# A change to a kernel

A Trainium2 kernel in raw Bass. Each change is traced through the code before it is run; then its result is given, and at the end why.

## The inputs

The reference program's inputs, by name, type and shape:

~~~text
dense_ctx: float32 [512, 16]
ids: int32 [512, 32]
tbl_0: float32 [1000, 16]
tbl_1: float32 [1250, 16]
tbl_2: float32 [1000, 16]
tbl_3: float32 [125000, 16]
tbl_4: float32 [1000, 16]
tbl_5: float32 [1000, 16]
tbl_6: float32 [125000, 16]
tbl_7: float32 [12500, 16]
tbl_8: float32 [1250, 16]
tbl_9: float32 [1000, 16]
tbl_10: float32 [12500, 16]
tbl_11: float32 [125000, 16]
tbl_12: float32 [1000, 16]
tbl_13: float32 [12500, 16]
tbl_14: float32 [12500, 16]
tbl_15: float32 [12500, 16]
tbl_16: float32 [12500, 16]
tbl_17: float32 [1250, 16]
tbl_18: float32 [1000, 16]
tbl_19: float32 [1250, 16]
tbl_20: float32 [1000, 16]
tbl_21: float32 [1250, 16]
tbl_22: float32 [125000, 16]
tbl_23: float32 [1000, 16]
tbl_24: float32 [1000, 16]
tbl_25: float32 [1000, 16]
tbl_26: float32 [1250, 16]
tbl_27: float32 [12500, 16]
tbl_28: float32 [12500, 16]
tbl_29: float32 [12500, 16]
tbl_30: float32 [1250, 16]
tbl_31: float32 [125000, 16]
W_top1: float32 [272, 512]
b_top1: float32 [512]
W_top2: float32 [512, 256]
b_top2: float32 [256]
W_top3: float32 [256, 1]
L0_rec_W0: float32 [128, 1024]
L0_rec_b0: float32 [128]
L0_rec_W1: float32 [128, 2048]
L0_rec_b1: float32 [128]
L0_rec_W2: float32 [128, 2048]
L0_rec_b2: float32 [128]
~~~

## The kernel

This version passes the check below. Parts that the changes do not touch are left out, as marked.

~~~python
from contextlib import ExitStack
from dataclasses import dataclass
import concourse.bass as bass
from concourse import mybir
P = 128
FIELDS, EMBED, BATCH = 32, 16, 512
HALF = 64
ROWS = 32
CHUNKS = BATCH // ROWS
N = ROWS * EMBED
GATHERS = FIELDS * ROWS // P
GROUP = 4
TILES = FIELDS * HALF // P
GROUPS = TILES // GROUP
ROT = FIELDS // 2
# ... lines 16 to 22 stand in the diff
I32 = mybir.dt.int32
U32 = mybir.dt.uint32
ALU = mybir.AluOpType
ACT = mybir.ActivationFunctionType
AX = mybir.AxisListType
assert N == 512 and TILES == 16 and GROUPS == 4
@dataclass(frozen=True)
class Pair:
    layer: int
# ... lines 32 to 35 left out
    by: str
    count: int
    split: int
@dataclass(frozen=True)
class Step:
    layer: int
    chunk: int
    k: int
    group: int
    pairs: tuple
    def by(self, *engines):
# ... lines 47 to 92 stand in the diff
        def psum(name):
            return ctx.enter_context(nc.psum_tensor(name, [P, N], F32))
        def sem(name):
            return ctx.enter_context(nc.semaphore(name))
        x_dram = nc.dram_tensor("x_scratch", (CHUNKS, 2 * FIELDS, N), F32, kind="Internal").ap()
        idx = sb("idx", [P, CHUNKS * GATHERS], I32)
        row0 = sb("row0", [P, CHUNKS * GATHERS], I32)
        rows_all = sb("rows_all", [P, CHUNKS * GATHERS], I32)
# ... lines 101 to 107 stand in the diff
        z = sb("z", [P, Z_SLOTS, GROUP, N])
        z_high = sb("z_high", [P, PAIR_SLOTS, 2, N], F32R)
        z_low = sb("z_low", [P, PAIR_SLOTS, 2, N], F32R)
        zl_full = sb("zl_full", [P, N])
        zl_high = sb("zl_high", [P, N], F32R)
        zl_parts = sb("zl_parts", [P, N], F32R)
        w_direct = sb("w_direct", [P, 2 * TILES, P])
        w_high = sb("w_high", [P, GROUP, P], F32R)
        w_low = sb("w_low", [P, GROUP, P], F32R)
        wl_high = sb("wl_high", [P, P], F32R)
        wl_parts = sb("wl_parts", [P, P], F32R)
        columns = sb("columns", [P, 11])
        bias, bt1, bt2, wt3 = columns[:, 0:3], columns[:, 3:7], columns[:, 7:9], columns[:, 9:11]
        kept01 = sb("kept01", [P, 2, N])
        kept2 = sb("kept2", [P, N])
        sum01 = sb("sum01", [P, BATCH])
        sum2 = sb("sum2", [P, BATCH])
        dense_rows = sb("dense_rows", [P, BATCH // P, COPIES, EMBED])
        dense_high = sb("dense_high", [COPIES * EMBED, BATCH], F32R)
        dense_parts = sb("dense_parts", [COPIES * EMBED, BATCH], F32R)
        result = sb("result", [P, BATCH // P])
        wt1_high = sb("wt1_high", [P, 2, N], F32R)
        wt1_low = sb("wt1_low", [P, 2, N], F32R)
        wd_high = sb("wd_high", [COPIES * EMBED, N], F32R)
        wd_parts = sb("wd_parts", [COPIES * EMBED, N], F32R)
        wt2_high = sb("wt2_high", [P, 2 * N], F32R)
# ... lines 134 to 139 stand in the diff
        wt2 = flat(x_pair[:, 0, 8:10, :])
        wd = x_pair[0:COPIES * EMBED, 0, 10, :]
        sum01_high, sum01_low = zl_high[:], zl_parts[:]
        sum2_high, sum2_low = z_high[:, 0, 0], z_low[:, 0, 0]
        hid1_high, hid1_low = [parts[:, 1:3].rearrange("p s i n -> p (s i) n") for parts in (z_high, z_low)]
        acc = [psum("acc0"), psum("acc1"), psum("acc2")]
        h1 = psum("h1")
        h2 = [psum("h2_even"), psum("h2_odd")]
        x_bank = psum("x_bank")
        spare = psum("spare")
# ... lines 150 to 155 stand in the diff
        rows_made = sem("rows_made")
        sym_made, w_rounded, w_ready = sem("sym_made"), sem("w_rounded"), sem("w_ready")
# ... lines 158 to 168 stand in the diff
        h_ready = [sem("h1_ready"), sem("h2_ready")]
        kept_out = [sem("kept0_out"), sem("kept1_out"), sem("kept2_out")]
        sum01_made, sum2_made = sem("sum01_made"), sem("sum2_made")
        top1_done, hid1_made, hid1_rounded, hid1_ready = (sem("top1_done"), sem("hid1_made"), sem("hid1_rounded"),
                                                          sem("hid1_ready"))
        top2_done, hid2_ready, top3_done = sem("top2_done"), sem("hid2_ready"), sem("top3_done")
        top_rounded, top_split, sum_rounded, sum_split = (sem("top_rounded"), sem("top_split"), sem("sum_rounded"),
                                                          sem("sum_split"))
        half_result, result_ready, out_stored = sem("half_result"), sem("result_ready"), sem("out_stored")
        def slot_of(pair):
            return pair.split % PAIR_SLOTS
        def products_of(pair):
# ... lines 181 to 245 stand in the diff
        @block.gpsimd
        def _(pool):
            def gather(c, j):
                rows = rows_all[:, c * GATHERS + j:c * GATHERS + j + 1]
                pool.indirect_dma_start(
                    gathered[:, c % X_SLOTS, j, :], None, table,
                    bass.IndirectOffsetOnAxis(ap=rows.bitcast(U32), axis=0),
                ).then_inc(gather_done[c % X_SLOTS], 16)
            pool.wait_ge(rows_made, 1)
# ... lines 255 to 273 stand in the diff
            nc.vector.tensor_tensor(rows_all[:], idx[:], row0[:], ALU.add).then_inc(rows_made, 1)
            dve.wait_ge(w0_here, 16)
            nc.vector.tensor_tensor(flat(w_sym), flat(w0[:, 0:GROUP]), flat(w0[:, GROUP:2 * GROUP]),
                                    ALU.add).then_inc(sym_made, 1)
            dve.wait_ge(w_rounded, 1)
            nc.vector.tensor_tensor(flat(w_low[:]), flat(w_sym), flat(w_high[:]).bitcast(F32),
                                    ALU.subtract).then_inc(w_ready, 1)
            dve.wait_ge(small_here, 16 * SMALL)
            dve.wait_ge(w_rounded, 2)
            nc.vector.scalar_tensor_tensor(out=wl_parts[:], in0=wl_high[:].bitcast(F32), scalar=signs[:, 1:2],
                                           in1=w0[:, 2 * GROUP], op0=ALU.mult, op1=ALU.add).then_inc(w_ready, 1)
            def free_slot(step):
                if step.group < Z_SLOTS:
                    return
                before = BY_GROUP[step.group - Z_SLOTS]
                for by, left in (("tensor", direct_used), ("pool", low_pool), ("vector", low_dve)):
                    pairs = before.by(by)
                    if pairs:
                        dve.wait_ge(left, pairs[-1].count + 1)
            def products0(step):
                dve.wait_ge(x0_here, X0_LOADS * 16 * step.chunk)
                nc.vector.tensor_tensor(z[:, step.group % Z_SLOTS], x_rep[:].unsqueeze(1).to_broadcast([P, GROUP, N]),
                                        x_rot[:], ALU.mult).then_inc(z_made, 1)
# ... lines 297 to 307 stand in the diff
                                            x_pair[:, chunk % 2, GROUP * k + first:GROUP * k + end, :],
                                            ALU.mult).then_inc(z_made if end == GROUP else first_made, 1)
            def low_part(pair):
                dve.wait_ge(high_made, pair.split + 1)
                nc.vector.tensor_tensor(z_low[:, slot_of(pair)], products_of(pair),
                                        z_high[:, slot_of(pair)].bitcast(F32), ALU.subtract).then_inc(low_dve, 1)
            def square_parts(chunk):
                dve.wait_ge(last_high, chunk + 1)
                nc.vector.scalar_tensor_tensor(out=zl_parts[:], in0=zl_high[:].bitcast(F32), scalar=signs[:, 0:1],
                                               in1=zl_full[:], op0=ALU.mult, op1=ALU.add).then_inc(last_parts, 1)
# ... lines 318 to 352 stand in the diff
            dve.wait_ge(top_rounded, 1)
            nc.vector.scalar_tensor_tensor(out=wd_parts[:], in0=wd_high[:].bitcast(F32),
                                           scalar=signs[0:COPIES * EMBED, 3:4],
                                           in1=wd, op0=ALU.mult, op1=ALU.add).then_inc(top_split, 1)
            split_top(top_rounded, 2, wt1, wt1_high[:], wt1_low[:], top_split)
            split_top(sum_rounded, 1, sum01[:], sum01_high, sum01_low, top_split)
            split_top(top_rounded, 3, wt2, wt2_high[:], wt2_low[:], top_split)
            sum_components(CHUNKS - 1, kept2[:], sum2, kept_out[2], sum2_made)
            split_top(sum_rounded, 2, sum2[:], sum2_high, sum2_low, sum_split)
            for m in range(4):
                split_top(hid1_rounded, m + 1, hid1[:, m, :], hid1_high[:, m, :], hid1_low[:, m, :], hid1_ready)
            dve.wait_ge(top3_done, 1)
            nc.vector.tensor_copy(result[:], out_bank[0][:, 0:BATCH // P]).then_inc(half_result, 1)
            dve.wait_ge(half_result, 1)
            nc.vector.tensor_tensor(result[:], out_bank[1][:, 0:BATCH // P], result[:],
# ... lines 368 to 373 stand in the diff
            for dst, src in smalls:
# ... lines 375 to 385 stand in the diff
                nc.scalar.activation(z_high[:, slot_of(pair)], products_of(pair), ACT.Copy).then_inc(high_made, 1)
            def squares(chunk):
                if chunk:
# ... lines 389 to 396 stand in the diff
                rows = slice(None) if half is None else slice(HALF * half, HALF * (half + 1))
# ... lines 398 to 404 stand in the diff
                if layer == 2:
                    if chunk:
                        act.wait_ge(sum2_made, chunk)
                    relu(kept2[:], 2).then_inc(kept_out[2], 1)
                    return
                if layer == 0:
                    if chunk:
                        wait_made(act, STEPS[1, chunk - 1, GROUPS - 1])
                    if chunk >= 2:
                        act.wait_ge(sum01_made, chunk - 1)
                elif chunk >= 2:
                    wait_made(act, STEPS[2, chunk - 2, GROUPS - 1])
                h = h1 if layer == 0 else h2[chunk % 2]
                relu(h[0:HALF, :], layer, 1)
                relu(h[HALF:P, :], layer, 1).then_inc(h_ready[layer], 1)
                relu(kept01[HALF * layer:HALF * (layer + 1), chunk % 2], layer, 0).then_inc(kept_out[layer], 1)
# ... lines 421 to 451 stand in the diff
            act.wait_ge(sum01_made, CHUNKS)
            nc.scalar.activation(sum01_high, sum01[:], ACT.Copy).then_inc(sum_rounded, 1)
            layer_out(2, CHUNKS - 1)
            act.wait_ge(sum2_made, CHUNKS)
            nc.scalar.activation(sum2_high, sum2[:], ACT.Copy).then_inc(sum_rounded, 1)
            for m in range(4):
                act.wait_ge(top1_done, m + 1)
                nc.scalar.activation(hid1[:, m, :], top_bank[m][:], ACT.Relu,
                                     bias=bt1[:, m:m + 1]).then_inc(hid1_made, 1)
                act.wait_ge(hid1_made, m + 1)
                nc.scalar.activation(hid1_high[:, m, :], hid1[:, m, :], ACT.Copy).then_inc(hid1_rounded, 1)
            for m in range(2):
                act.wait_ge(top2_done, m + 1)
# ... lines 465 to 476 stand in the diff
            def unsplit(pair, step):
# ... lines 478 to 484 stand in the diff
                first = TILES * (pair.layer - 1) + GROUP * pair.k + 2 * pair.i
                for i in range(2):
                    op = nc.tensor.matmul(acc[pair.layer][:], w_direct[:, first + i], products_of(pair)[:, i],
                                          start=i == 0 and pair is OPENS[pair.layer, pair.chunk],
                                          stop=i == 1 and pair is CLOSES[pair.layer, pair.chunk])
                op.then_inc(direct_used, 1)
            def split(pair):
                open_bank(pair)
                slot = slot_of(pair)
                pe.wait_ge(low_dve if pair.by == "vector" else low_pool, pair.count + 1)
                for part, (w, zs) in enumerate(((w_high, z_high), (w_low, z_high), (w_high, z_low))):
                    for i in range(2):
                        op = nc.tensor.matmul(acc[0][:], w[:, 2 * pair.i + i], zs[:, slot, i],
                                              start=part == i == 0 and pair is OPENS[pair.layer, pair.chunk],
                                              stop=part == 2 and i == 1 and pair is CLOSES[pair.layer, pair.chunk])
                    if pair.i == 1 and part == 0:
                        pe.wait_ge(last_parts, pair.chunk + 1)
                        nc.tensor.matmul(acc[0][:], wl_parts[:], zl_parts[:], start=False, stop=False)
                op.then_inc(pairs_used, 1)
            def three_products(bank, w, cols, x, start, stop):
# ... lines 505 to 533 stand in the diff
                cols = slice(m * P, (m + 1) * P)
                nc.tensor.matmul(top_bank[m][:], wd_parts[:, cols], dense_parts[:], start=True, stop=False)
                three_products(top_bank[m], (wt1_high[:, 0], wt1_low[:, 0]), cols, (sum01_high, sum01_low),
                               False, False)
            pe.wait_ge(sum_split, 1)
            for m in range(4):
                three_products(top_bank[m], (wt1_high[:, 1], wt1_low[:, 1]), slice(m * P, (m + 1) * P),
                               (sum2_high, sum2_low), False, True).then_inc(top1_done, 1)
            pe.wait_ge(top_split, 4)
            for k in range(4):
                pe.wait_ge(hid1_ready, k + 1)
                for m in range(2):
                    first = k * 2 * P + m * P
                    op = three_products(acc[m], (wt2_high, wt2_low), slice(first, first + P),
# ... lines 548 to 550 left out
            for k in range(2):
                pe.wait_ge(hid2_ready, k + 1)
                for m in range(4):
                    rows = hid2[:, k, :].rearrange("p (b m) -> p m b", m=4)[:, m, :]
                    op = nc.tensor.matmul(out_bank[k][:, m:m + 1], rows, wt3[:, k:k + 1], start=True, stop=True)
            op.then_inc(top3_done, 1)
def kernel(**inputs):
    import concourse.bacc as bacc
    import numpy as np
    from concourse.bass_utils import run_bass_kernel_spmd
# ... lines 561 to 567 stand in the diff
    signs[2 * EMBED:COPIES * EMBED, 2] = -1.0
    signs[1 * EMBED:2 * EMBED, 3] = -1.0
    arrays = {
# ... lines 571 to 576 stand in the diff
    }
    w0 = np.asarray(inputs["L0_rec_W0"]).reshape(P, FIELDS, FIELDS)
    f = np.arange(FIELDS)[:, None, None]
    other = (f + 1 + np.arange(ROT).reshape(1, GROUP, GROUP).transpose(0, 2, 1)) % FIELDS
    tall = w0[:, other, f].copy()
    tall[:, :, GROUP - 1, GROUP - 1] = 0.0
    square = np.zeros((P, FIELDS, GROUP, 1), np.float32)
    square[:, :, 0:3, 0] = w0[:, f[:, :, 0], f[:, :, 0]]
    arrays["W0"] = np.concatenate([w0[:, f, other], tall, square], axis=3).transpose(1, 2, 3, 0).reshape(P, -1)
    for i in (1, 2):
        w = np.asarray(inputs[f"L0_rec_W{i}"]).reshape(P, 2, TILES, HALF)
        arrays[f"W{i}"] = w.transpose(1, 3, 2, 0).reshape(P, -1)
    for name in ("W_top1", "W_top2"):
        arrays[name] = np.asarray(inputs[name])
    per_row = [inputs[name] for name in ("L0_rec_b0", "L0_rec_b1", "L0_rec_b2", "b_top1", "b_top2", "W_top3")]
    arrays["columns"] = np.concatenate([np.asarray(a).reshape(-1, P) for a in per_row], axis=0).T
    arrays = {f"in_{name}": np.ascontiguousarray(a) for name, a in arrays.items()}
    nc = bacc.Bacc("TRN2", target_bir_lowering=False, num_devices=1)
# ... lines 595 to 600 stand in the diff
~~~

## The check

Each version is built for the chip and then run in the instruction-level simulator with its race detector on. The run must end, and the outputs must be finite and agree with the reference within bounds. A version can fail by a data race, a semaphore race, a deadlock, NaN or inf, wrong values, a read of memory that it has not written, or a refusal by the build. The simulator fills memory that was never written with NaN and refuses most reads of bytes that still belong to an earlier tile. The race detector takes semaphore waits and drains, with what follows from them, as order. Queue order serves between TensorE's matmuls and transposes, except in the row-tile case below; on another engine it does not order a compute instruction's write after an earlier compute instruction's read, whatever the distance. It also counts as data races, when nothing orders them, two engines on one PSUM bank and 32-partition quadrant, reads included; two matmuls from different row tiles of one tiling mode into one bank and quadrant; and two Pool instructions in which different Q7 cores both read or both write the same 16 partitions, the cores being counted from each operand's start partition. A wait on an engine's compute instruction covers its earlier compute instructions. Most reads of SBUF or PSUM bytes last written under another tensor's name are refused, padding included.

## Change 1, to the kernel above

~~~diff
--- before.py
+++ after.py
@@ -16,7 +16,7 @@
 COPIES = 3
 Z_SLOTS, PAIR_SLOTS, X_SLOTS = 5, 3, 4
 X0_LOADS, SMALL, TOPS = GROUP + 1, 2, COPIES + 2
-BUSY = 12
+BUSY, BUSY_FROM = 24, 4
 AHEAD = 3
 F32 = mybir.dt.float32
 F32R = mybir.dt.float32r
@@ -47,46 +47,45 @@
         return [pair for pair in self.pairs if pair.by in engines]
 TURN = ((1, 0), (2, 0), (1, 1), (2, 1), (0, 0), (1, 2), (1, 3), (2, 2), (2, 3))
 OF = {0: 1, 1: 0, 2: -1}
-def hands(c, layer, k):
-    if layer == 0:
-        return ("vector", "vector") if c < 0 else ("pool", "pool")
-    return "tensor", "tensor"
+FIRST = ([(1, 0, k) for k in range(GROUPS)] + [(2, 0, 0), (0, 1, 0)] + [(2, 0, k) for k in range(1, GROUPS)]
+         + [(1, 1, 0), (1, 1, 1), (0, 2, 0), (1, 1, 2), (1, 1, 3)])
+def hands(layer, chunk):
+    return ("pool", "pool") if layer == 0 and chunk else ("tensor", "tensor")
 def plan():
     counts = {"group": 0, "tensor": 0, "vector": 0, "pool": 0, "split": 0}
-    def step(c, layer, chunk, k):
+    def step(layer, chunk, k):
         pairs = []
-        for i, by in enumerate(hands(c, layer, k)):
+        for i, by in enumerate(hands(layer, chunk)):
             pairs.append(Pair(layer, chunk, k, i, counts["group"], by, counts[by], counts["split"]))
             counts[by] += 1
             counts["split"] += by != "tensor"
         counts["group"] += 1
         return Step(layer, chunk, k, pairs[0].group, tuple(pairs))
-    start = step(-1, 0, 0, 0)
-    iterations = [[step(c, layer, c + OF[layer], k) for layer, k in TURN if 0 <= c + OF[layer] < CHUNKS]
-                  for c in range(CHUNKS + 1)]
-    return start, iterations
+    start = step(0, 0, 0)
+    order = FIRST + [(layer, c + OF[layer], k) for c in range(2, CHUNKS + 1) for layer, k in TURN
+                     if c + OF[layer] < CHUNKS]
+    return start, [step(*of) for of in order]
 START, PLAN = plan()
-STEPS = {(step.layer, step.chunk, step.k): step for steps in PLAN for step in steps} | {(0, 0, 0): START}
+STEPS = {(step.layer, step.chunk, step.k): step for step in PLAN} | {(0, 0, 0): START}
 BY_GROUP = {step.group: step for step in STEPS.values()}
+PLACE = {(step.layer, step.chunk, step.k): n for n, step in enumerate(PLAN)}
+RELU2, SUM01, SUM2 = 3, 1, 4
 def behind():
-    places = [(c, n) for c, steps in enumerate(PLAN) for n in range(len(steps))]
-    due = {place: [] for place in [*places, "left"]}
-    for at, (c, n) in enumerate(places):
-        for pair in PLAN[c][n].by("vector", "pool"):
-            after = at + (2 if pair.layer == 0 else 1)
-            due[places[after] if after < len(places) else "left"].append(pair)
+    due = {n: [] for n in range(len(PLAN) + 2)}
+    for n, step in enumerate(PLAN):
+        for pair in step.by("vector", "pool"):
+            due[n + (2 if pair.layer == 0 else 1)].append(pair)
     return due
 BEHIND = behind()
 ORDER = list(START.pairs)
-for c, steps in enumerate(PLAN):
-    for n, step in enumerate(steps):
-        ORDER += step.by("tensor") + BEHIND[c, n]
-ORDER += BEHIND["left"]
+for n, step in enumerate(PLAN):
+    ORDER += step.by("tensor") + BEHIND[n]
 OPENS = {(pair.layer, pair.chunk): pair for pair in reversed(ORDER)}
 CLOSES = {(pair.layer, pair.chunk): pair for pair in ORDER}
+assert not BEHIND[len(PLAN)] and not BEHIND[len(PLAN) + 1]
 def flat(tiles):
     return tiles.rearrange("p t o -> p (t o)")
-def dlrm_tower(nc, idx_in, row0_in, ident_in, signs_in, columns_in, table, dense, w0_in, w12_in, w_top1, w_top2, out):
+def dlrm_tower(nc, idx_in, row0_in, ident_in, sel_in, signs_in, columns_in, table, dense, w0_in, w12_in, w_top1, w_top2, out):
     with ExitStack() as ctx:
         def sb(name, shape, dt=F32):
             return ctx.enter_context(nc.sbuf_tensor(name, shape, dt))
@@ -101,7 +100,6 @@
         ident = sb("ident", [P, P])
         signs = sb("signs", [P, 4])
         gathered = sb("gathered", [P, X_SLOTS, GATHERS, EMBED])
-        x_t = sb("x_t", [P, 2, P])
         x_pair = sb("x_pair", [P, 2, TILES, N])
         x_rep = sb("x_rep", [P, N])
         x_rot = sb("x_rot", [P, GROUP, N])
@@ -134,6 +132,8 @@
         wt2_low = sb("wt2_low", [P, 2 * N], F32R)
         w0 = z[:, 2].rearrange("p t n -> p (t n)")[:, 0:(2 * GROUP + 1) * P].rearrange("p (t o) -> p t o", o=P)
         w_sym = z[:, 3].rearrange("p t n -> p (t n)")[:, 0:GROUP * P].rearrange("p (t o) -> p t o", o=P)
+        x_first = x_rot[0:FIELDS, 0, :]
+        sel = x_rot[0:FIELDS, 1:3].rearrange("p t n -> p (t n)")[:, 0:X0_LOADS * P].rearrange("p (t o) -> p t o", o=P)
         hid1 = x_pair[:, 0, 0:4, :]
         hid2 = x_pair[:, 0, 4:6, :]
         wt1 = x_pair[:, 0, 6:8, :]
@@ -150,6 +150,7 @@
         dense_bank = spare
         out_bank = [acc[2], h1]
         top_bank = [h1, h2[0], x_bank, spare]
+        rep_bank, rot_bank = x_bank, [acc[1], acc[2], h2[0], h2[1]]
         idx_here, w0_here = sem("idx_here"), sem("w0_here")
         w12_here = [sem("w1_here"), sem("w2_here")]
         ident_here, small_here, top_here = sem("ident_here"), sem("small_here"), sem("top_here")
@@ -158,11 +159,12 @@
         dense_rounded = sem("dense_rounded")
         dense_here, dense_turned, dense_ready = sem("dense_here"), sem("dense_turned"), sem("dense_ready")
         gather_done = [sem(f"gather_{s}") for s in range(X_SLOTS)]
-        x_turned, x_copied, x0_here = sem("x_turned"), sem("x_copied"), sem("x0_here")
+        first_here, sel_here, spread, x0_here = sem("first_here"), sem("sel_here"), sem("spread"), sem("x0_here")
         x_stored = [sem("x_stored_even"), sem("x_stored_odd")]
-        start_here = [sem(f"start_here_{j}") for j in range(GROUP + 1)]
+        first_pair_here = [sem(f"first_pair_here_{k}") for k in range(GROUPS)]
         xp_here = [[sem(f"xp_here_{b}_{k}") for k in range(GROUPS)] for b in range(2)]
-        start_made, z_made, first_made = sem("start_made"), sem("z_made"), sem("first_made")
+        start_made, start_done = sem("start_made"), sem("start_done")
+        z_made, first_made = sem("z_made"), sem("first_made")
         last_made, last_high, last_parts = sem("last_made"), sem("last_high"), sem("last_parts")
         high_made, low_dve, low_pool = sem("high_made"), sem("low_dve"), sem("low_pool")
         pairs_used, direct_used = sem("pairs_used"), sem("direct_used")
@@ -181,65 +183,61 @@
             return z[:, pair.group % Z_SLOTS, 2 * pair.i:2 * pair.i + 2]
         def wait_made(eng, step):
             eng.wait_ge(z_made, step.group)
+        def store_x(eng, c):
+            eng.wait_ge(gather_done[c % X_SLOTS], 16 * GATHERS * (c // X_SLOTS + 1))
+            for half in range(2):
+                rows = x_dram[c, half * FIELDS:(half + 1) * FIELDS, :]
+                eng.dma_start(rows.rearrange("f (q n) -> (f q) n", q=GROUP),
+                              gathered[:, c % X_SLOTS].rearrange("p j e -> p (j e)")).then_inc(x_stored[c % 2], 16)
+        def load_x0(eng, c):
+            eng.wait_ge(x_stored[c % 2], 32 * (c // 2 + 1))
+            x = x_dram[c]
+            eng.dma_start(x_rep[:], x[0:FIELDS].unsqueeze(1).to_broadcast([FIELDS, GROUP, N])).then_inc(x0_here, 16)
+            for j in range(GROUP):
+                rotated = bass.AP(x.tensor, x.offset + (1 + GROUP * j) * N, [[N, FIELDS], [N, GROUP], [1, N]])
+                eng.dma_start(x_rot[:, j, :], rotated).then_inc(x0_here, 16)
         block = ctx.enter_context(nc.Block())
         @block.sync
         def _(sp):
             sp.dma_start(idx[:], idx_in).then_inc(idx_here, 16)
             sp.dma_start(row0[:], row0_in).then_inc(idx_here, 16)
             sp.dma_start(flat(w0), w0_in).then_inc(w0_here, 16)
-            for layer in range(2):
-                sp.dma_start(flat(w_direct[:, layer * TILES:(layer + 1) * TILES]), w12_in[layer]).then_inc(
-                    w12_here[layer], 16)
-            def store_x(c):
-                sp.wait_ge(x_copied, c + 1)
-                for half in range(2):
-                    rows = x_dram[c, half * FIELDS:(half + 1) * FIELDS, :]
-                    sp.dma_start(rows.rearrange("(q j) (e b) -> (j e) q b", j=GATHERS, b=ROWS),
-                                 x_t[:, c % 2].rearrange("p (q b) -> p q b", b=ROWS)).then_inc(x_stored[c % 2], 16)
-            def load_x0(c):
-                sp.wait_ge(x_stored[c % 2], 32 * (c // 2 + 1))
-                x = x_dram[c]
-                here = start_here if c == 0 else [x0_here] * X0_LOADS
-                sp.dma_start(x_rep[:], x[0:FIELDS].unsqueeze(1).to_broadcast([FIELDS, GROUP, N])).then_inc(here[0], 16)
-                for j in range(GROUP):
-                    rotated = bass.AP(x.tensor, x.offset + (1 + GROUP * j) * N, [[N, FIELDS], [N, GROUP], [1, N]])
-                    sp.dma_start(x_rot[:, j, :], rotated).then_inc(here[1 + j], 16)
+            sp.dma_start(flat(w_direct[:, 0:TILES]), w12_in[0]).then_inc(w12_here[0], 16)
             def load_pair(c, k):
                 for a in range(2):
                     rows = x_dram[c, ROT * a + GROUP * k:ROT * a + GROUP * (k + 1), :]
                     sp.dma_start(x_pair[HALF * a:HALF * (a + 1), c % 2, GROUP * k:GROUP * (k + 1), :],
                                  rows.unsqueeze(0).to_broadcast([HALF, GROUP, N])).then_inc(xp_here[c % 2][k], 16)
-            store_x(0)
-            load_x0(0)
-            for k in range(2):
-                load_pair(0, k)
-            store_x(1)
-            sp.wait_ge(start_made, GROUP)
-            sp.wait_ge(last_made, 1)
-            load_x0(1)
-            for k in range(2, GROUPS):
-                load_pair(0, k)
+            sp.wait_ge(gather_done[0], 16 * GATHERS)
+            sp.dma_start(x_first, gathered[:, 0].rearrange("p j e -> p (j e)")).then_inc(first_here, 16)
+            store_x(sp, 0)
+            sp.wait_ge(x_stored[0], 32)
+            x = x_dram[0]
+            for t in range(TILES):
+                both = bass.AP(x.tensor, x.offset + t * N, [[ROT * N, 2], [0, HALF], [1, N]])
+                sp.dma_start(x_pair[:, 0, t, :], both).then_inc(first_pair_here[t // GROUP], 16)
+            sp.dma_start(flat(w_direct[:, TILES:2 * TILES]), w12_in[1]).then_inc(w12_here[1], 16)
+            sp.wait_ge(x_stored[1], 32)
             for k in range(GROUPS):
                 load_pair(1, k)
-            for c, steps in enumerate(PLAN):
-                if c + 2 < CHUNKS:
-                    store_x(c + 2)
-                for step in steps:
-                    if step.layer == 0 and c + 2 < CHUNKS:
-                        wait_made(sp, step)
-                        sp.wait_ge(last_made, c + 2)
-                        load_x0(c + 2)
-                    if step.layer == 2 and c + 1 < CHUNKS:
-                        wait_made(sp, step)
-                        load_pair(c + 1, step.k)
-                if c == CHUNKS - 1:
-                    wait_made(sp, steps[-1])
-                    tops = [(wd[EMBED * i:EMBED * (i + 1)], w_top1[2 * P:, :]) for i in range(COPIES)] + [
-                        (wt1, w_top1[0:2 * P, :].rearrange("(k p) n -> p k n", p=P)),
-                        (wt2.rearrange("p (k n) -> p k n", k=4), w_top2.rearrange("(k p) n -> p k n", p=P))]
-                    assert len(tops) == TOPS
-                    for dst, src in tops:
-                        sp.dma_start(dst, src).then_inc(top_here, 16)
+            for step in PLAN:
+                if step.layer == 1 and step.k == 0 and step.chunk + 2 < CHUNKS:
+                    store_x(sp, step.chunk + 2)
+                if step.layer == 0 and step.chunk + 1 < CHUNKS:
+                    wait_made(sp, step)
+                    sp.wait_ge(last_made, step.chunk + 1)
+                    load_x0(sp, step.chunk + 1)
+                if step.layer == 2 and step.chunk + 2 < CHUNKS:
+                    wait_made(sp, step)
+                    load_pair(step.chunk + 2, step.k)
+            wait_made(sp, STEPS[1, CHUNKS - 1, GROUPS - 1])
+            wait_made(sp, STEPS[2, CHUNKS - 2, GROUPS - 1])
+            tops = [(wd[EMBED * i:EMBED * (i + 1)], w_top1[2 * P:, :]) for i in range(COPIES)] + [
+                (wt1, w_top1[0:2 * P, :].rearrange("(k p) n -> p k n", p=P)),
+                (wt2.rearrange("p (k n) -> p k n", k=4), w_top2.rearrange("(k p) n -> p k n", p=P))]
+            assert len(tops) == TOPS
+            for dst, src in tops:
+                sp.dma_start(dst, src).then_inc(top_here, 16)
             sp.wait_ge(result_ready, 1)
             sp.dma_start(out.rearrange("(p m) o -> p (m o)", p=P), result[:]).then_inc(out_stored, 16)
             sp.wait_ge(out_stored, 16)
@@ -255,19 +253,21 @@
             for c in range(AHEAD):
                 for j in range(GATHERS):
                     gather(c, j)
-            for c, steps in enumerate(PLAN):
-                ahead = c + AHEAD
-                if X_SLOTS <= ahead < CHUNKS:
-                    pool.wait_ge(x_turned, ahead - X_SLOTS + 1)
-                for n, step in enumerate(steps):
-                    for pair in step.by("pool"):
-                        pool.wait_ge(high_made, pair.split + 1)
-                        nc.gpsimd.tensor_tensor(z_low[:, slot_of(pair)], products_of(pair),
-                                                z_high[:, slot_of(pair)].bitcast(F32),
-                                                ALU.subtract).then_inc(low_pool, 1)
-                    if n == 0 and ahead < CHUNKS:
-                        for j in range(GATHERS):
-                            gather(ahead, j)
+            for step in PLAN:
+                for pair in step.by("pool"):
+                    pool.wait_ge(high_made, pair.split + 1)
+                    nc.gpsimd.tensor_tensor(z_low[:, slot_of(pair)], products_of(pair),
+                                            z_high[:, slot_of(pair)].bitcast(F32),
+                                            ALU.subtract).then_inc(low_pool, 1)
+                ahead = step.chunk + AHEAD
+                if step.layer == 1 and step.k == 0 and ahead < CHUNKS:
+                    if ahead >= X_SLOTS:
+                        before = ahead - X_SLOTS
+                        pool.wait_ge(x_stored[before % 2], 32 * (before // 2 + 1))
+                        if before == 0:
+                            pool.wait_ge(first_here, 16)
+                    for j in range(GATHERS):
+                        gather(ahead, j)
         @block.vector
         def _(dve):
             dve.wait_ge(idx_here, 32)
@@ -297,11 +297,14 @@
             def products(step):
                 chunk, k = step.chunk, step.k
                 if step.layer == 1:
-                    dve.wait_ge(xp_here[chunk % 2][k], 32 * (chunk // 2 + 1))
+                    if chunk:
+                        dve.wait_ge(xp_here[chunk % 2][k], 32 * ((chunk + 1) // 2))
+                    else:
+                        dve.wait_ge(first_pair_here[k], 16 * GROUP)
                 if k == 0:
                     dve.wait_ge(h_ready[step.layer - 1], chunk + 1)
                 h = h1 if step.layer == 1 else h2[chunk % 2]
-                runs = ((0, 2), (2, 4)) if step is PLAN[0][0] else ((0, 4),)
+                runs = ((0, 2), (2, 4)) if step is PLAN[0] else ((0, 4),)
                 for first, end in runs:
                     nc.vector.tensor_tensor(z[:, step.group % Z_SLOTS, first:end],
                                             h[:].unsqueeze(1).to_broadcast([P, end - first, N]),
@@ -318,35 +321,29 @@
             def sum_components(chunk, kept, total, ready, made):
                 dve.wait_ge(ready, chunk + 1)
                 nc.vector.tensor_reduce(total[:, chunk * ROWS:(chunk + 1) * ROWS],
-                                        kept.rearrange("p (e b) -> p b e", b=ROWS), AX.X, ALU.add).then_inc(made, 1)
-            dve.wait_ge(start_here[0], 16)
+                                        kept.rearrange("p (b e) -> p b e", b=ROWS), AX.X, ALU.add).then_inc(made, 1)
             for j in range(GROUP):
-                dve.wait_ge(start_here[1 + j], 16)
-                nc.vector.tensor_tensor(z[:, 0, j], x_rep[:], x_rot[:, j, :], ALU.mult).then_inc(start_made, 1)
-            for pair in START.pairs:
-                low_part(pair)
+                dve.wait_ge(spread, j + 2)
+                nc.vector.tensor_tensor(z[:, 0, j], rep_bank[:], rot_bank[j][:], ALU.mult).then_inc(start_made, 1)
             square_parts(0)
-            for c, steps in enumerate(PLAN):
-                for n, step in enumerate(steps):
-                    free_slot(step)
-                    (products if step.layer else products0)(step)
-                    for pair in BEHIND[c, n]:
-                        if pair.by == "vector":
-                            low_part(pair)
-                    if step.layer == 0:
-                        square_parts(step.chunk)
-                    if c >= 1 and n == 2:
-                        sum_components(c - 1, kept01[:, (c - 1) % 2], sum01, kept_out[1], sum01_made)
-                    if c >= 2 and n == 3:
-                        sum_components(c - 2, kept2[:], sum2, kept_out[2], sum2_made)
-                if c == 1:
+            for n, step in enumerate(PLAN):
+                free_slot(step)
+                (products if step.layer else products0)(step)
+                for pair in BEHIND[n]:
+                    if pair.by == "vector":
+                        low_part(pair)
+                if step.layer == 0:
+                    square_parts(step.chunk)
+                for chunk in range(CHUNKS):
+                    if n == PLACE[2, chunk, 0] + SUM01:
+                        sum_components(chunk, kept01[:, chunk % 2], sum01, kept_out[1], sum01_made)
+                    if n == PLACE[2, chunk, GROUPS - 1] + SUM2:
+                        sum_components(chunk, kept2[:], sum2, kept_out[2], sum2_made)
+                if step is STEPS[1, 3, 0]:
                     dve.wait_ge(dense_rounded, 1)
                     nc.vector.scalar_tensor_tensor(
                         out=dense_parts[:], in0=dense_high[:].bitcast(F32), scalar=signs[0:COPIES * EMBED, 2:3],
                         in1=dense_bank[0:COPIES * EMBED, :], op0=ALU.mult, op1=ALU.add).then_inc(dense_ready, 1)
-            for pair in BEHIND["left"]:
-                if pair.by == "vector":
-                    low_part(pair)
             def split_top(rounded, count, full, high, low, done):
                 dve.wait_ge(rounded, count)
                 nc.vector.tensor_tensor(low, full, high.bitcast(F32), ALU.subtract).then_inc(done, 1)
@@ -368,6 +365,7 @@
                                     ALU.add).then_inc(result_ready, 1)
         @block.scalar
         def _(act):
+            act.dma_start(sel, sel_in).then_inc(sel_here, 16)
             act.dma_start(ident[:], ident_in).then_inc(ident_here, 16)
             smalls = [(signs[:], signs_in), (columns[:], columns_in)]
             assert len(smalls) == SMALL
@@ -375,11 +373,6 @@
                 act.dma_start(dst, src).then_inc(small_here, 16)
             for i in range(COPIES):
                 act.dma_start(dense_rows[:, :, i, :], dense.rearrange("(t p) e -> p t e", p=P)).then_inc(dense_here, 16)
-            def copy_x(c):
-                act.wait_ge(x_turned, c + 1)
-                if c >= 2:
-                    act.wait_ge(x_stored[c % 2], 32 * (c // 2))
-                nc.scalar.activation(x_t[:, c % 2], x_bank[:, 0:P], ACT.Copy).then_inc(x_copied, 1)
             def high_part(pair):
                 if pair.split >= PAIR_SLOTS:
                     act.wait_ge(pairs_used, pair.split - PAIR_SLOTS + 1)
@@ -389,8 +382,8 @@
                     act.wait_ge(x0_here, X0_LOADS * 16 * chunk)
                     act.wait_ge(last_parts, chunk)
                 else:
-                    act.wait_ge(start_here[0], 16)
-                nc.scalar.activation(zl_full[:], x_rep[:], ACT.Square).then_inc(last_made, 1)
+                    act.wait_ge(spread, 1)
+                nc.scalar.activation(zl_full[:], x_rep[:] if chunk else rep_bank[:], ACT.Square).then_inc(last_made, 1)
                 act.wait_ge(last_made, chunk + 1)
                 nc.scalar.activation(zl_high[:], zl_full[:], ACT.Copy).then_inc(last_high, 1)
             def relu(dst, layer, half=None):
@@ -398,7 +391,9 @@
                 return nc.scalar.activation(dst, acc[layer][rows, :], ACT.Relu, bias=bias[rows, layer:layer + 1])
             def layer_out(layer, chunk):
                 closes = CLOSES[layer, chunk]
-                if closes.by == "tensor":
+                if closes in START.pairs:
+                    act.wait_ge(start_done, 1)
+                elif closes.by == "tensor":
                     act.wait_ge(direct_used, closes.count + 1)
                 else:
                     act.wait_ge(pairs_used, closes.split + 1)
@@ -421,31 +416,26 @@
             act.wait_ge(sym_made, 1)
             nc.scalar.activation(flat(w_high[:]), flat(w_sym), ACT.Copy).then_inc(w_rounded, 1)
             nc.scalar.activation(wl_high[:], w0[:, 2 * GROUP], ACT.Copy).then_inc(w_rounded, 1)
-            copy_x(0)
             act.wait_ge(small_here, 16 * SMALL)
             squares(0)
-            for pair in START.pairs:
-                act.wait_ge(start_made, 2 * (pair.i + 1))
-                high_part(pair)
-            copy_x(1)
-            act.wait_ge(dense_turned, 1)
-            nc.scalar.activation(dense_high[:], dense_bank[0:COPIES * EMBED, :], ACT.Copy).then_inc(dense_rounded, 1)
-            layer_out(0, 0)
-            for c, steps in enumerate(PLAN):
-                for n, step in enumerate(steps):
-                    if c >= 1 and n == 1:
-                        layer_out(1, c - 1)
-                    if c >= 2 and n == 2:
-                        layer_out(2, c - 2)
-                    if step.layer == 0:
-                        squares(step.chunk)
-                        if c + 2 < CHUNKS:
-                            copy_x(c + 2)
-                    for pair in step.by("vector", "pool"):
-                        wait_made(act, step)
-                        high_part(pair)
-                    if n == len(steps) - 1 and c + 1 < CHUNKS:
-                        layer_out(0, c + 1)
+            for n, step in enumerate(PLAN):
+                if step.layer and step.k == 0:
+                    layer_out(step.layer - 1, step.chunk)
+                    if step is STEPS[1, 0, 0]:
+                        store_x(act, 1)
+                        load_x0(act, 1)
+                for chunk in range(CHUNKS):
+                    if n == PLACE[2, chunk, GROUPS - 1] + RELU2:
+                        layer_out(2, chunk)
+                if step.layer == 0:
+                    squares(step.chunk)
+                for pair in step.by("vector", "pool"):
+                    wait_made(act, step)
+                    high_part(pair)
+                if step is STEPS[1, 2, 0]:
+                    act.wait_ge(dense_turned, 1)
+                    nc.scalar.activation(dense_high[:], dense_bank[0:COPIES * EMBED, :],
+                                         ACT.Copy).then_inc(dense_rounded, 1)
             act.wait_ge(top_here, 16 * TOPS)
             for high, full in ((wd_high, wd), (wt1_high, wt1), (wt2_high, wt2)):
                 nc.scalar.activation(high[:], full, ACT.Copy).then_inc(top_rounded, 1)
@@ -465,12 +455,6 @@
                 nc.scalar.activation(hid2[:, m, :], acc[m][:], ACT.Relu, bias=bt2[:, m:m + 1]).then_inc(hid2_ready, 1)
         @block.tensor
         def _(pe):
-            def turn_x(c):
-                pe.wait_ge(gather_done[c % X_SLOTS], 16 * GATHERS * (c // X_SLOTS + 1))
-                if c:
-                    pe.wait_ge(x_copied, c)
-                nc.tensor.transpose(x_bank[:, 0:P], gathered[:, c % X_SLOTS].rearrange("p j e -> p (j e)"),
-                                    ident[:]).then_inc(x_turned, 1)
             def open_bank(pair):
                 if pair is OPENS[pair.layer, pair.chunk] and pair.chunk:
                     pe.wait_ge(kept_out[pair.layer], pair.chunk)
@@ -478,7 +462,7 @@
                 open_bank(pair)
                 if pair is OPENS[pair.layer, 0]:
                     pe.wait_ge(w12_here[pair.layer - 1], 16)
-                if step is PLAN[0][0] and pair.i == 0:
+                if step is PLAN[0] and pair.i == 0:
                     pe.wait_ge(first_made, 1)
                 else:
                     wait_made(pe, step)
@@ -505,29 +489,40 @@
                 for n, (i, j) in enumerate(((0, 0), (1, 0), (0, 1))):
                     op = nc.tensor.matmul(bank[:], w[i][:, cols], x[j], start=start and n == 0, stop=stop and n == 2)
                 return op
+            def spread_first():
+                pe.wait_ge(sel_here, 16)
+                pe.wait_ge(first_here, 16)
+                for j, bank in enumerate([rep_bank, *rot_bank]):
+                    nc.tensor.matmul(bank[:], sel[:, j], x_first, start=True, stop=True).then_inc(spread, 1)
+            def start():
+                for pair in START.pairs:
+                    for i in range(2):
+                        pe.wait_ge(start_made, 2 * pair.i + i + 1)
+                        op = nc.tensor.matmul(acc[0][:], w_sym[:, 2 * pair.i + i], products_of(pair)[:, i],
+                                              start=pair.i == i == 0, stop=False)
+                    op.then_inc(direct_used, 1)
+                pe.wait_ge(w_ready, 2)
+                pe.wait_ge(last_parts, 1)
+                nc.tensor.matmul(acc[0][:], wl_parts[:], zl_parts[:], start=False, stop=True).then_inc(start_done, 1)
+            def turn_dense():
+                pe.wait_ge(dense_here, 16 * COPIES)
+                for i in range(BATCH // P):
+                    op = nc.tensor.transpose(dense_bank[0:COPIES * EMBED, i * P:(i + 1) * P],
+                                             dense_rows[:, i].rearrange("p c e -> p (c e)"), ident[:])
+                op.then_inc(dense_turned, 1)
             pe.wait_ge(ident_here, 16)
-            turn_x(0)
-            pe.wait_ge(w_ready, 2)
+            pe.wait_ge(gather_done[0], 16 * BUSY_FROM)
             for _ in range(BUSY):
-                nc.tensor.transpose(acc[2][:, 0:P], ident[:], ident[:])
-            for pair in START.pairs:
-                split(pair)
-            turn_x(1)
-            pe.wait_ge(dense_here, 16 * COPIES)
-            for i in range(BATCH // P):
-                op = nc.tensor.transpose(dense_bank[0:COPIES * EMBED, i * P:(i + 1) * P],
-                                         dense_rows[:, i].rearrange("p c e -> p (c e)"), ident[:])
-            op.then_inc(dense_turned, 1)
-            for c, steps in enumerate(PLAN):
-                for n, step in enumerate(steps):
-                    for pair in step.by("tensor"):
-                        unsplit(pair, step)
-                    for pair in BEHIND[c, n]:
-                        split(pair)
-                    if n == 2 and c + 2 < CHUNKS:
-                        turn_x(c + 2)
-            for pair in BEHIND["left"]:
-                split(pair)
+                nc.tensor.transpose(acc[0][:, 0:P], ident[:], ident[:])
+            spread_first()
+            start()
+            for n, step in enumerate(PLAN):
+                for pair in step.by("tensor"):
+                    unsplit(pair, step)
+                for pair in BEHIND[n]:
+                    split(pair)
+                if step is STEPS[1, 1, 0]:
+                    turn_dense()
             pe.wait_ge(dense_ready, 1)
             pe.wait_ge(top_split, 3)
             for m in range(4):
@@ -561,7 +556,10 @@
     tables = [np.asarray(inputs[f"tbl_{f}"]) for f in range(FIELDS)]
     first = np.concatenate([[0], np.cumsum([t.shape[0] for t in tables])[:-1]]).astype(np.int32)
     lay = lambda a: np.ascontiguousarray(
-        a.reshape(CHUNKS, ROWS, P // ROWS, GATHERS).transpose(2, 1, 0, 3).reshape(P, CHUNKS * GATHERS))
+        a.reshape(CHUNKS, GROUP, GATHERS, FIELDS).transpose(3, 1, 0, 2).reshape(P, CHUNKS * GATHERS))
+    near = 1 + GROUP * np.arange(GROUP)[:, None, None] + np.arange(FIELDS)[:, None] + np.arange(GROUP)
+    takes = np.concatenate([np.arange(FIELDS).repeat(GROUP).reshape(1, P), near.reshape(GROUP, P) % FIELDS])
+    sel = (np.arange(FIELDS)[:, None, None] == takes).astype(np.float32)
     signs = np.zeros((P, 4), np.float32)
     signs[1::GROUP, 0] = -1.0
     signs[2::GROUP, 1] = -1.0
@@ -571,6 +569,7 @@
         "idx": lay(np.asarray(inputs["ids"])),
         "row0": lay(np.broadcast_to(first, (BATCH, FIELDS))),
         "ident": np.eye(P, dtype=np.float32),
+        "sel": sel,
         "signs": signs,
         "table": np.concatenate(tables, axis=0),
         "dense_ctx": np.asarray(inputs["dense_ctx"]),
@@ -595,6 +594,6 @@
     ap = {name[3:]: nc.dram_tensor(name, a.shape, mybir.dt.from_np(a.dtype), kind="ExternalInput").ap()
           for name, a in arrays.items()}
     out = nc.dram_tensor("out", (BATCH, 1), F32, kind="ExternalOutput").ap()
-    dlrm_tower(nc, ap["idx"], ap["row0"], ap["ident"], ap["signs"], ap["columns"], ap["table"], ap["dense_ctx"],
+    dlrm_tower(nc, ap["idx"], ap["row0"], ap["ident"], ap["sel"], ap["signs"], ap["columns"], ap["table"], ap["dense_ctx"],
                ap["W0"], [ap["W1"], ap["W2"]], ap["W_top1"], ap["W_top2"], out)
     return run_bass_kernel_spmd(nc, [arrays], core_ids=[0]).results[0]["out"]
~~~

### Trace

1. The diff, hunk by hunk.
- Constants: `BUSY` 24, `BUSY_FROM`; `RELU2, SUM01, SUM2`.
- `hands`, `plan`, `FIRST`: flat `PLAN`; START moves to "tensor".
- `x_t` is removed; `x_first` and `sel` are views of `x_rot`; `rep_bank` is `x_bank`, `rot_bank` is acc1, acc2, h2_even, h2_odd.
- Semaphores: `x_turned`, `x_copied`, `start_here` go; `first_here`, `sel_here`, `spread`, `first_pair_here`, `start_done` come.
- `store_x` and `load_x0` take an engine; the SP order is rewritten.
- Pool: gathers wait on `x_stored`.
- Vector: START products come from two banks; sums are placed by `PLACE`.
- Scalar: loads `sel`, squares from `rep_bank`, issues `store_x(1)` and `load_x0(1)`.
- Tensor: `spread_first`, `start`, `turn_dense`.
- Host: new `idx` layout and `sel` array.

2. Group and split numbers. START is group 0 with tensor counts 0 and 1. `FIRST` gives (1,0,0..3) groups 1-4, (2,0,0) group 5, (0,1,0) group 6, (2,0,1..3) groups 7-9. `z_made` rises once per PLAN step, so `wait_made` at `step.group` is exact. Group 5 reuses slot 0 and waits `direct_used` 2, which the two START pairs raise in `start()`. The first split is 0, in (0,1,0). These counts agree.

3. Overlays. `sel` is 5*128 = 640 columns of the 1024 in `x_rot[0:32,1:3]`; `x_first` is 512 columns of slot 0. Host `takes` is (5,128), so `sel` is (32,5,128), as the view. Could `load_x0(act, 1)` overwrite them early? ACT first passes `act.wait_ge(start_done, 1)`, on a matmul issued after the spread matmuls. Both overlays are dead by then. `w_sym` in slot 3 is rewritten by group 3, whose engine has passed `h_ready[0]`, which follows `start_done`.

4. First DMA. `x_first` is [32,512], its source [128,128]; both hold 16384 elements, and partition 4f+q carries 128 elements of field f, so row-major order agrees. The passing x_rep load also pairs a [128,512] destination with a [32,4,512] source. Pool reuses slot 0 at ahead = 4 only after `x_stored[0]` 32 and `first_here` 16, so both readers are covered.

5. START products. The line is `nc.vector.tensor_tensor(z[:, 0, j], rep_bank[:], rot_bank[j][:], ALU.mult)`, after `dve.wait_ge(spread, j + 2)`. Are both inputs legal? Both are PSUM tensors. The Trainium skill (PSUM) says a VectorE instruction may take at most one tensor input from PSUM, and that with two the chip reads the second as zeros without reporting an error. The unchanged tail copies `out_bank[0]` to `result` before adding `out_bank[1]`, so it takes one. This is a fault of operands; whether the builder refuses it is not settled by a printed line, and the chip behaviour described is silent.

6. Who else reads `rep_bank` then? ACT runs `squares(0)`: `act.wait_ge(spread, 1)`, then `activation(zl_full[:], ... rep_bank[:], ACT.Square).then_inc(last_made, 1)`. Vector starts at spread 2. Does anything order them? Before its four products Vector waits `w_rounded` 2 and `small_here`; ACT's incs of `w_rounded` come before `squares(0)`, so they do not cover it. Vector first waits on `last_high`, in `square_parts(0)`, after all four products. ACT waits on no `start_made`. Both read x_bank, partitions 0-127, unordered. The Trainium skill states that ScalarE-read with VectorE-read on one bank and quadrant collides, and the check counts reads. This is a data race on every trip through the start.

7. Spread writes against those reads. The five matmuls go to five different banks, and each reader waits for its bank's count, so PE writing `rot_bank[1]` does not touch what is read. PE then waits `start_made` 1 to 4 in `start()`, so acc1 and acc2 are not reopened under Vector's reads. h2 is next written by ACT in `layer_out(1, 0)`, later than `start_done`.

8. x_dram on SP. `store_x(sp, 0)` is followed by `sp.wait_ge(x_stored[0], 32)` before the 16 first pair loads; each `first_pair_here[k]` reaches 64 = 16*GROUP. `load_pair(1, k)` follows `x_stored[1]` 32, which ACT's `store_x(act, 1)` raises. In the loop, (1,0,0) issues `store_x(sp, 2)`, raising `x_stored[0]` from 32 to 64. At index 4, (2,0,0) runs `wait_made`, z_made 5, then `load_pair(2, 0)`, which reads `x_dram[2, 0:4]` and `[16:20]`. Where is the wait for 64? It stands in `load_x0(sp, 2)`, reached at (0,1,0), index 5, one step later. `load_pair` holds none.

9. Could z_made 5 imply that store? Vector's way to group 5 passes `h_ready`, `first_pair_here` and `direct_used`; ACT waits only `x_stored[1]` for chunk 1; Pool's first wait on `x_stored[0]` asks for only 32. None covers the second store. Both DMAs are issued by SP, but the Trainium skill (DMA) says that two DMAs through one engine are not ordered and a later read can be stale. This is a second data race, in DRAM. At a middle trip, `load_pair(3,0)` at (2,1,0) follows `load_x0(sp, 3)` at (0,2,0), and `load_pair(4,0)` follows (0,3,0), so only chunk 2, k = 0 is exposed.

10. Pair counts: chunk 1 waits `xp_here[1][k]` 32, chunk 2 waits `xp_here[0][k]` 32, chunk 3 waits 64, chunk 15 waits 256 after eight loads. `x0_here` 80*chunk holds, since the next load follows z_made and `last_made`. No cyclic wait appears: SP's stop at `x_stored[1]` needs ACT after `start_done`, and that needs only SP's earlier `first_here` DMA.

11. Ranking. Two unordered pairs are found: ACT and Vector reading x_bank, and `store_x(2)` against `load_pair(2, 0)`. The bank conflict comes first in time. The two-PSUM-input product would give zeros or a refusal; a refusal would come earlier, but no printed check of the builder makes it certain. The forecast is a data race, with refusal as the chief alternative.

Verdict before the run: it fails with a data race (chance of passing: 6 in 100).

### Result

The version was refused by the build.

~~~text
AssertionError: tensor_tensor: in0 and in1 cannot both be in PSUM; an instruction reads at most one non-scalar input from PSUM (copy one to SBUF first)
  line 597, in kernel: dlrm_tower(nc, ap["idx"], ap["row0"], ap["ident"], ap["sel"], ap["signs"], ap["columns"], ap["table"], ap["dense_ctx"],
  line 271, in dlrm_tower: @block.vector
  line 327, in _: nc.vector.tensor_tensor(z[:, 0, j], rep_bank[:], rot_bank[j][:], ALU.mult).then_inc(start_made, 1)
~~~

## Trying a fix

Step 5 named it: line 327 multiplies `rep_bank` by `rot_bank[j]`, both PSUM. One SBUF copy in `x_rep` also serves step 6's square. Mended too: step 8's missing wait on `x_stored`, and `BUSY_FROM` 4, whose wait leaves four unordered gather increments uncounted.

~~~diff
--- before.py
+++ after.py
@@ -17,5 +17,5 @@
 Z_SLOTS, PAIR_SLOTS, X_SLOTS = 5, 3, 4
 X0_LOADS, SMALL, TOPS = GROUP + 1, 2, COPIES + 2
-BUSY, BUSY_FROM = 24, 4
+BUSY, BUSY_FROM = 24, 8
 AHEAD = 3
 F32 = mybir.dt.float32
@@ -164,5 +164,5 @@
         first_pair_here = [sem(f"first_pair_here_{k}") for k in range(GROUPS)]
         xp_here = [[sem(f"xp_here_{b}_{k}") for k in range(GROUPS)] for b in range(2)]
-        start_made, start_done = sem("start_made"), sem("start_done")
+        start_made, start_done, rep_copied = sem("start_made"), sem("start_done"), sem("rep_copied")
         z_made, first_made = sem("z_made"), sem("first_made")
         last_made, last_high, last_parts = sem("last_made"), sem("last_high"), sem("last_parts")
@@ -230,4 +230,5 @@
                 if step.layer == 2 and step.chunk + 2 < CHUNKS:
                     wait_made(sp, step)
+                    sp.wait_ge(x_stored[step.chunk % 2], 32 * (step.chunk // 2 + 2))
                     load_pair(step.chunk + 2, step.k)
             wait_made(sp, STEPS[1, CHUNKS - 1, GROUPS - 1])
@@ -323,7 +324,8 @@
                 nc.vector.tensor_reduce(total[:, chunk * ROWS:(chunk + 1) * ROWS],
                                         kept.rearrange("p (b e) -> p b e", b=ROWS), AX.X, ALU.add).then_inc(made, 1)
+            dve.wait_ge(rep_copied, 1)
             for j in range(GROUP):
                 dve.wait_ge(spread, j + 2)
-                nc.vector.tensor_tensor(z[:, 0, j], rep_bank[:], rot_bank[j][:], ALU.mult).then_inc(start_made, 1)
+                nc.vector.tensor_tensor(z[:, 0, j], x_rep[:], rot_bank[j][:], ALU.mult).then_inc(start_made, 1)
             square_parts(0)
             for n, step in enumerate(PLAN):
@@ -384,5 +386,7 @@
                 else:
                     act.wait_ge(spread, 1)
-                nc.scalar.activation(zl_full[:], x_rep[:] if chunk else rep_bank[:], ACT.Square).then_inc(last_made, 1)
+                    nc.scalar.activation(x_rep[:], rep_bank[:], ACT.Copy).then_inc(rep_copied, 1)
+                    act.wait_ge(rep_copied, 1)
+                nc.scalar.activation(zl_full[:], x_rep[:], ACT.Square).then_inc(last_made, 1)
                 act.wait_ge(last_made, chunk + 1)
                 nc.scalar.activation(zl_high[:], zl_full[:], ACT.Copy).then_inc(last_high, 1)
~~~

Each START product now takes one PSUM input, and only ACT reads `x_bank` at the start. `load_x0(act, 1)` overwrites `x_rep` after `start_done`, which follows every reader. The new SP wait asks for a store that SP issued earlier, so it closes no cycle. Eight gathers make 128, the full count of chunk 0. The Scalar and Tensor blocks have not been built yet, and the reshaping DMA into `x_first` has not been run; those are the main risks. Chance of passing: 66 in 100.

The patched version passed the check.

The run confirms that the build accepts the new operands and that the patched version passes in the simulator; it was not run on a chip. The patch cures the fault. It gives up the overlap of the PE warm-up with the last four gathers, and `BUSY_FROM` 8 and the SP wait were not tested alone. That wait is needed for chunk 2, k = 0; a single wait before that load would serve.

## Why change 1 failed

A VectorE instruction takes at most one tensor input from PSUM: the PSUM page of the Trainium skill gives the limit, in which pointer scalars do not count, and the builder enforces it on this `tensor_tensor`, whatever the semaphores do. The lines replaced read `x_rep[:]` and `x_rot[:, j, :]`, both in SBUF, which is what protected the earlier product.

The build refuses this version, so no program exists and nothing reaches a chip.

The trace in hindsight. Step 5 found the cause, quoted the line and the rule, then set it aside: "whether the builder refuses it is not settled by a printed line". Step 11 therefore ranked a data race above it. The check printed above lists a refusal by the build among the ways to fail, and a refusal precedes every simulated event. An operand fault certain on every schedule should have led.

The two races of steps 6 and 8 to 9 were not run. Their reasoning stands on recount, and the patched version has neither: `squares` reads `x_rep[:]`, which leaves ACT's copy as the only reader of `rep_bank` on ACT or Vector, and SP waits for 64 on `x_stored[0]` before `load_pair(2, 0)`.

No step looked at `pe.wait_ge(gather_done[0], 16 * BUSY_FROM)`, which counted 64 of the 128 that eight gathers raise. Where the increments are equal, as the gathers' 16 each, one that a wait does not count is safe only when it is ordered after the wait or after the counted ones. No printed line orders the last four gathers so, but no run tested that wait.

Step 10 is loose where it says that `start_done` needs only SP's `first_here` DMA: it also needs SP's `idx`, `row0` and `w0` loads, but SP issues those earlier still, so no cycle follows.

To carry over. When a change moves inputs of a VectorE instruction from SBUF to PSUM, count its PSUM tensor inputs, pointer scalars aside. Two in a `tensor_tensor` are refused while building, so rank that ahead of any race found in the same code.
